# A change to a kernel

A Trainium2 kernel in raw Bass. Each change is traced through the code before it is run; then its result is given, and at the end why.

## The inputs

From the reference program:

~~~python
kernel_name = 'mk_seq_preln_d2_jaxref_r4_0c2a8e'
~~~

The reference program's inputs, by name, type and shape:

~~~text
L0_attn_hidden_states: float32 [16, 512, 256]
L0_attn_Wq: float32 [256, 256]
L0_attn_Wk: float32 [256, 256]
L0_attn_Wv: float32 [256, 256]
L0_attn_Wo: float32 [256, 256]
L0_ffn_w_gate: int32 [768, 256]
L0_ffn_w_up: int32 [768, 256]
L0_ffn_w_down: int32 [256, 768]
L1_attn_norm_g: float32 [256]
L1_attn_norm_b: float32 [256]
L1_attn_f_Win: float32 [1024, 256]
L1_attn_f_convw: float32 [512, 1, 4]
L1_attn_f_convb: float32 [512]
L1_attn_f_Wx: float32 [48, 512]
L1_attn_f_Wdt: float32 [512, 16]
L1_attn_f_bdt: float32 [512]
L1_attn_f_Alog: float32 [512, 16]
L1_attn_f_D: float32 [512]
L1_attn_f_Wout: float32 [256, 512]
L1_attn_b_Win: float32 [1024, 256]
L1_attn_b_convw: float32 [512, 1, 4]
L1_attn_b_convb: float32 [512]
L1_attn_b_Wx: float32 [48, 512]
L1_attn_b_Wdt: float32 [512, 16]
L1_attn_b_bdt: float32 [512]
L1_attn_b_Alog: float32 [512, 16]
L1_attn_b_D: float32 [512]
L1_attn_b_Wout: float32 [256, 512]
L1_ffn_w_gate: float32 [704, 256]
L1_ffn_w_up: float32 [704, 256]
L1_ffn_w_down: float32 [256, 704]
~~~

## The kernel

This version passes the check below. Parts that the changes do not touch are left out, as marked.

~~~python
from contextlib import ExitStack
import concourse.bass as bass
from concourse import mybir
ALU = mybir.AluOpType
ACT = mybir.ActivationFunctionType
AX = mybir.AxisListType
F32 = mybir.dt.float32
BF16 = mybir.dt.bfloat16
I32 = mybir.dt.int32
U32 = mybir.dt.uint32
P = 128
EPS = 1e-5
INT8_SCALE = 1.0 / 127.0
FP4_BLOCK = 16
FP4_MAX = 6.0
FP4_MIN_SCALE = 1e-12
SHRINK = 1.0 - 2.0 ** -23
HALF_GRID = 1.5 * 2.0 ** 22
EXPONENT = 0x7F800000
class Signal:
    def __init__(self, sem, per, count, idle):
        self.sem, self.per, self.count, self.idle = sem, per, count, idle
    def at(self, b, n):
        b, off = b if isinstance(b, tuple) else (b, 0)
        return b * self.per + (off * self.per + n)
    def by(self, b, n):
        if not isinstance(b, int):
            return self.sem, self.at(b, n)
        value = min(self.at(b, n), self.per * self.count) if self.per else n
        return (self.sem, value) if value > 0 else (self.idle, 1)
def moved(b, d):
    if isinstance(b, int):
        return b + d
    reg, off = b if isinstance(b, tuple) else (b, 0)
    return (reg, off + d)
def block_kernel(nc, x, Wq, Wk, Wv, Wo, l0_gate, l0_up, l0_down, norm_g, norm_b, mamba, l1_gate, l1_up, l1_down, out):
    B, T, D = x.shape
    NT = T // P
    KD = D // P
    HEADS, HD = 16, 16
    G = 4
    NG = HEADS // G
    FH = l0_gate.shape[0]
    NF = FH // P
    DI, DR = mamba[0]["Wdt"].shape
    NM = DI // P
    NS = mamba[0]["Alog"].shape[1]
    FI = l1_gate.shape[0]
    FIH = FI // 2
    NI = -(-FI // P)
    RI = FI - (NI - 1) * P
    GP = FI // 8
    TAPS = mamba[0]["convw"].shape[2]
    PAD = TAPS - 1
    SLOTS = 2 * NS * NM
    HALF = NS * NM
    HBS = 3
    EBS = 3
    QHEAD, QTAIL = 6, 3
    QOPS = QHEAD + QTAIL
    UNITS = [[(0, 0)], [(1, 0)], [(2, 0), (3, 2 * P)]]
    NU = len(UNITS)
    ORDER = (0, 2, 1, 3)
    with ExitStack() as ctx:
        def sb(name, shape, dt=F32):
            return ctx.enter_context(nc.sbuf_tensor(name, shape, dt))
        def signal(name, per=0):
            return Signal(ctx.enter_context(nc.semaphore(name)), per, B, ready)
        ready = ctx.enter_context(nc.semaphore("ready"))
        def scratch(name, cols, dt=F32):
            return nc.dram_tensor(name, (P, cols), dt, kind="Internal").ap()
# ... lines 72 to 80 left out
        Dp = sb("Dp", [P, 2, NM])
        Aneg = sb("Aneg", [P, 2, NM, NS])
        wU = sb("wU", [P, KD, DI])
        wZ = sb("wZ", [P, KD, DI])
# ... lines 85 to 99 left out
        brow = nc.dram_tensor("brow", (2, NS, T), F32, kind="Internal").ap()
# ... lines 101 to 105 left out
        def carve(arena, cols, **dims):
            v = arena[:, at[0]:at[0] + cols]
            at[0] += cols
            return v.rearrange(dims["view"], **{k: n for k, n in dims.items() if k != "view"}) if dims else v
# ... lines 110 to 115 left out
        zs = carve(arena_m, NM * T, **per_m)
        yT = carve(arena_m, NT * DI, view="p (i d) -> p i d", i=NT)
        lx, cx = [carve(arena_m, 2 * T, view="p (c t) -> p c t", c=2) for _ in range(2)]
        xTq = carve(arena_m, KD * T, view="p (k t) -> p k t", k=KD)
# ... lines 120 to 122 left out
        bS = sb("bS", [P, 2, T])
        hc = sb("hc", [P, 2, DI])
        Ct = sb("Ct", [P, 2, NT, NS])
        vx = sb("vx", [P, NT, HEADS, 2 * HD])
        arena_a = sb("arena_a", [P, 9728])
        def part(first, cols):
            return arena_a[:, first:first + cols]
        xn = part(0, NT * D).rearrange("p (i d) -> p i d", i=NT)
        on = xl = xn
# ... lines 132 to 146 left out
        NBLK = NT * D // FP4_BLOCK
# ... lines 148 to 159 left out
        psum = ctx.enter_context(nc.psum_tensor("psum", [P, 8, T], F32))
        EB = [psum[:, i, :] for i in range(EBS)]
        HT = [psum[:, EBS + i, :] for i in range(2)]
        SB = [psum[:, EBS + 2 + i, :] for i in range(3)]
        SUMS = 2
# ... lines 165 to 190 left out
        a_s_ps, a_sq = signal("a_s_ps", NG * NU * G), signal("a_sq", NG * NU * G)
        a_mask, a_av = signal("a_mask", NG * NU), signal("a_av", NG * NU)
        a_ot, a_z = signal("a_ot", NG), signal("a_z", NG)
        a_rec, a_on = signal("a_rec", NG), signal("a_on", NG)
        a_onT_ps, a_onT = signal("a_onT_ps", KD), signal("a_onT", KD)
        a_wo, a_res = signal("a_wo", 2), signal("a_res", 2)
        f_xT_ps, f_hi, f_rest, f_lo = signal("f_xT_ps", KD), signal("f_hi", KD), signal("f_rest", KD), signal("f_lo", 2)
        f_g_ps, f_gc, f_sg = signal("f_g_ps", NF), signal("f_gc", NF), signal("f_sg", 2)
        f_u_ps, f_h = signal("f_u_ps", NF), signal("f_h", NF)
        f_dn, f_out = signal("f_dn", NT), signal("f_out", 2)
        m_x = signal("m_x", 1)
        m_xT_ps, m_xT = signal("m_xT_ps", KD), signal("m_xT", KD)
        q_x, q_xq = signal("q_x", QHEAD), signal("q_xq", QTAIL)
        q_xT_ps, q_xT = signal("q_xT_ps", KD), signal("q_xT", KD)
        q_g_ps, q_gc, q_sg = signal("q_g_ps", 2 * NT), signal("q_gc", 2 * NT), signal("q_sg", NT)
        q_u_ps, q_h = signal("q_u_ps", 2 * NT), signal("q_h", 2 * NT)
        q_hx, q_hq = signal("q_hx", QHEAD * NT), signal("q_hq", QTAIL * NT)
        q_hT_ps, q_hT = signal("q_hT_ps", 2 * NT), signal("q_hT", 3 * NT)
        q_dn, q_out = signal("q_dn", NT), signal("q_out", NT)
        m_u_ps, m_up = signal("m_u_ps", 2 * NM), signal("m_up", 2 * NM)
        m_conv, m_u = signal("m_conv", 2 * PAD * NM), signal("m_u", 2)
        m_xd_ps, m_xd, m_brow = signal("m_xd_ps", 2), signal("m_xd", 2), signal("m_brow", 32)
        m_ct_ps, m_ct = signal("m_ct_ps", 2), signal("m_ct", 2)
        m_dt_ps, m_ab, m_rl = signal("m_dt_ps", 2 * NM), signal("m_ab", 2 * NM), signal("m_rl", 2 * NM)
        m_ex, m_ln = signal("m_ex", 2 * NM), signal("m_ln", 2 * NM)
        m_c1, m_c2 = signal("m_c1", 2 * NM), signal("m_c2", 2 * NM)
        m_sum, m_du, m_uD = signal("m_sum", 4 * NM), signal("m_du", 2 * NM), signal("m_uD", 2 * NM)
        m_uT_ps, m_y0 = signal("m_uT_ps", 2 * NT), signal("m_y0", 2 * NT)
        m_z_ps, m_zc, m_zs = signal("m_z_ps", 2 * NM), signal("m_zc", 2 * NM), signal("m_zs", 2)
        m_yb, m_yg = signal("m_yb", 2 * NT), signal("m_yg", 2 * NT)
        m_op, m_res = signal("m_op", 2 * NT), signal("m_res", 4)
        m_bs = [signal(f"m_bs{c}", 16 * NS) for c in range(2)]
        m_dbu, m_dA, m_scan = signal("m_dbu", SLOTS), signal("m_dA", SLOTS), signal("m_scan", SLOTS)
        m_hT = signal("m_hT", SLOTS)
        m_y, m_hc, m_yl = signal("m_y", SLOTS // 2), signal("m_hc", SLOTS // 2), signal("m_yl", SLOTS // 2)
        PLAN = {eng: [[] for _ in range(SLOTS)] for eng in ("PE", "ACT", "DVE", "POOL", "SP")}
        def row(piece, r, ahead, first=0, **slots):
            for eng, where in slots.items():
                for k, j in enumerate(where):
                    PLAN[eng][j].append((piece, r, ahead, first + k))
        for j0, r, ahead, outs, res in ((0, 1, -1, (8, 9, 10, 11), (10, 12)), (HALF, 0, 0, (74, 75, 77, 78), (76, 79))):
            row("d_turn", r, ahead, PE=[j0 + 2, j0 + 4, j0 + 5, j0 + 6])
            row("i_turn", 1 - r, 0, PE=[j0 + 3, j0 + 5, j0 + 6, j0 + 7], ACT=[j0 + 4, j0 + 6, j0 + 7, j0 + 8])
            row("d_gate", r, ahead, DVE=[j0 + 3, j0 + 5, j0 + 6, j0 + 7])
            row("d_out", r, ahead, PE=outs, DVE=res)
        UNIT = [11 + 3 * gu for gu in range(NG * NU)]
        row("a_onturn", None, 1, PE=[53, 53], ACT=[54, 54])
        row("a_wo", None, 1, PE=[55, 56], DVE=[57, 58])
        row("f_stat", None, 1, DVE=[58, 59, 59], ACT=[60])
        row("f_norm", None, 1, DVE=[61], ACT=[62])
        row("f_turn", None, 1, PE=[63, 63], ACT=[64, 64])
        row("f_rest", None, 1, DVE=[65, 65, 66, 66])
        row("f_gate", None, 1, PE=[67, 67, 68, 68, 69, 70], ACT=[68, 68, 69, 69, 70, 71])
        row("f_silu", None, 1, ACT=[70, 72])
        row("f_up", None, 1, PE=[71, 72, 73, 74, 75, 76], DVE=[73, 73, 74, 75, 76, 77])
        row("f_down", None, 1, PE=[78, 80, 82, 84], DVE=[81, 86])
        row("m_stat2", None, 1, DVE=[82, 86, 86], ACT=[87])
        row("m_norm2", None, 1, DVE=[88], ACT=[89])
        row("m_stat3", None, 1, DVE=[90, 90, 90], ACT=[91])
        row("m_norm3", None, 1, DVE=[92], ACT=[93])
        row("m_x", None, 1, POOL=[91])
        row("m_turn", None, 1, PE=[94, 94], ACT=[95, 95])
        row("q_stat", None, -1, DVE=[20, 22, 23], ACT=[26])
        row("q_norm", None, -1, DVE=[27], ACT=[63])
        row("q_quant", None, -1, DVE=[66, 67, 67, 68, 69, 70], POOL=[71, 72, 73])
        row("q_turn", None, -1, PE=[85, 85], ACT=[86, 86])
        for i in range(NT):
            j = 88 + 6 * i
            row("q_gate", None, -1, first=2 * i, PE=[j, j + 1], ACT=[j + 1, j + 2])
# ... lines 260 to 284 left out
        for j0, j, r, ahead in ((13, 30, 1, 0), (97, 107, 0, 1)):
# ... lines 286 to 290 left out
            row("p_dt", r, ahead, PE=[j + c for c in late], ACT=[j + c + 1 - r for c in late], DVE=[j + c + 2 - r for c in late],
                POOL=[j + c + 3 for c in late])
# ... lines 293 to 308 left out
        LEAVES = {
# ... lines 310 to 324 left out
        HELD = range(14, 53)
# ... lines 326 to 344 left out
        def bank(piece, r, n):
            return SB[bank_of[piece, r, n]]
        def exists(b):
            return not isinstance(b, int) or 0 <= b < B
        def take_bank(pe, b, piece, r, n):
            jobs = jobs_of[bank_of[piece, r, n]]
            at_ = [q for q, job in enumerate(jobs) if (job[0], job[1], job[3]) == (piece, r, n)][0]
            here = moved(b, -jobs[at_][2])
            for back in range(1, 4 * len(jobs)):
                turn, q = divmod(at_ - back, len(jobs))
                prev, pr, pahead, pn = jobs[q]
                pb = moved(here, turn + pahead)
                if exists(pb):
                    for sig, count in LEAVES[prev][1](pr, pn):
                        pe.wait_ge(*sig.by(pb, count))
                    return
        def side(eng, work, b, j):
            for piece, r, ahead, k in PLAN[eng][j]:
                if piece in work and exists(moved(b, ahead)):
                    work[piece](moved(b, ahead), r, k)
        def spot(b, j):
            return moved(b, j // SLOTS), j % SLOTS
        def sequences(eng, one):
            for b in (-2, -1, 0, 1):
                one(b)
            with eng.Fori(2, B - 2) as b:
                one(b)
            for b in (B - 2, B - 1, B):
                one(b)
        def apart(eng):
            eng.sem_inc(passed[eng].sem, 1)
        at[0] = 0
# ... lines 377 to 380 left out
        s_int = [carve(arena_m, NF * D) for _ in range(3)]
        s_alog = carve(arena_m, 2 * NM * NS, view="p (r m n) -> p r m n", r=2, m=NM)
        s_fp4 = [carve(arena_m, 8 * D) for _ in range(2)] + [carve(arena_m, KD * FI)]
        d_win = [carve(arena_m, KD * 2 * DI, view="p (k n) -> p k n", k=KD) for _ in range(2)]
# ... lines 385 to 393 left out
        wtmp = xnT[:, :, :].rearrange("p k t -> p (k t)")
        w_am, w_inv, w_sc = [hc[:, 0, c * NBLK:(c + 1) * NBLK] for c in range(3)]
        jobs = []
        for r in range(2):
# ... lines 398 to 427 left out
        NJ = len(jobs)
        STORES = 12
# ... lines 430 to 432 left out
        def _(sp):
            for r in range(2):
                w = mamba[r]
                sp.dma_start(s_win[r], w["Win"].rearrange("(j p) d -> p j d", p=P)).then_inc(loaded["mamba"].sem, 16)
                sp.wait_ge(zero_set.sem, 3)
                sp.dma_start(s_wx[r][0:2 * NS, :], w["Wx"][DR:DR + 2 * NS, :]).then_inc(loaded["mamba"].sem, 16)
                sp.dma_start(s_wx[r][96 + DR * r:96 + DR * (r + 1), :], w["Wx"][0:DR, :]).then_inc(loaded["mamba"].sem, 16)
                sp.dma_start(s_wdt[:, :, 96 + DR * r:96 + DR * (r + 1)],
# ... lines 441 to 474 left out
            def load_part(w, dst, b, r):
                sp.dma_start(dst, kept[f"{w}{r}"].rearrange("p (k n) -> p k n", k=dst.shape[1])).then_inc(ld_r[w].sem, 16)
            def load_u(b, r, _):
                sp.wait_ge(*m_u_ps.by(moved(b, r - 1), NM * (2 - r)))
                load_part("U", wU[:, :, :], b, r)
            def load_z(b, r, _):
                sp.wait_ge(*m_z_ps.by(moved(b, r - 1), NM * (2 - r)))
                load_part("Z", wZ[:, :, :], b, r)
            def load_x(b, r, _):
                sp.wait_ge(*m_xd_ps.by(moved(b, r - 1), 2 - r))
                load_part("X", wX[:, :, :], b, r)
            def load_o(b, r, _):
                sp.wait_ge(*m_op.by(moved(b, r - 1), NT * (2 - r)))
                load_part("O", wO[:, :, :], b, r)
            def load_attn(b, _, __):
                sp.wait_ge(*q_u_ps.by(moved(b, -3), 2 * NT))
                apart(sp)
                sp.wait_ge(*f_dn.by(moved(b, -1), NT))
                for dst, w in ((wq, Wq), (wk, Wk), (wv, Wv), (wo, Wo)):
                    sp.dma_start(dst, w.rearrange("(k p) n -> p k n", p=P)).then_inc(ld_attn.sem, 16)
            def load_g0(b, _, __):
                sp.wait_ge(*q_dn.by(moved(b, -3), NT))
                apart(sp)
                sp.wait_ge(*f_u_ps.by(moved(b, -1), NF))
                sp.dma_start(wA[:, :], kept["A0"]).then_inc(ld_g0.sem, 16)
            def load_d0(b, _, __):
                sp.wait_ge(*a_wo.by(b, 2))
                sp.dma_start(wB[:, 0:NF * D], kept["B0"]).then_inc(ld_d0.sem, 16)
            def load_d1(b, _, __):
                sp.wait_ge(*f_u_ps.by(moved(b, 2), NF))
                apart(sp)
                sp.wait_ge(*q_dn.by(moved(b, -1), NT))
                sp.dma_start(wA[:, 0:(NI - 1) * D], kept["A1"][:, 0:(NI - 1) * D]).then_inc(ld_d1.sem, 16)
                sp.dma_start(wA[0:RI, (NI - 1) * D:NI * D], kept["A1"][0:RI, (NI - 1) * D:NI * D]).then_inc(ld_d1.sem, 16)
            def load_g1(b, _, __):
                sp.wait_ge(*f_dn.by(moved(b, 2), NT))
                apart(sp)
                sp.wait_ge(*q_u_ps.by(moved(b, -1), 2 * NT))
                sp.dma_start(wB[:, :], kept["B1"]).then_inc(ld_g1.sem, 16)
            def load_in(b, _, __):
                which = index(b)
                sp.wait_ge(*m_x.by(moved(b, -1), 1))
                sp.dma_start(xA[:, :, :], x_v[which]).then_inc(x_in.sem, 16)
            def store(b, _, __):
                which = index(b)
                sp.wait_ge(*q_out.by(b, NT))
                sp.dma_start(y_v[which], xF[:, :, :]).then_inc(y_out.sem, 16)
            def index(b):
                return b[0] + b[1] if isinstance(b, tuple) else b
            def keep_rows(b, r, _):
                sp.wait_ge(*m_xd.by(b, r + 1))
                sp.dma_start(brow[r], xd[0:NS, :]).then_inc(m_brow.sem, 16)
            work = {"l_U": load_u, "l_Z": load_z, "l_X": load_x, "l_O": load_o, "l_attn": load_attn, "l_g0": load_g0, "l_d0": load_d0,
                    "l_d1": load_d1, "l_g1": load_g1, "l_x": load_in, "store": store, "p_rows": keep_rows}
            def spread_b(b, s):
                r, n = divmod(s, NS)
                if n == 0:
                    sp.wait_ge(*m_brow.by(b, 16 * (r + 1)))
                    apart(sp)
                sp.wait_ge(*m_dbu.by(b, NM * (s - 1)))
                sp.dma_start(bS[:, s % 2, :], brow[r, n:n + 1, :].to_broadcast([P, T])).then_inc(m_bs[s % 2].sem, 16)
            def one(b):
                for j in range(SLOTS):
                    side("SP", work, b, j)
                    sb_, jb = spot(b, j + 7)
                    if jb % NM == 0 and exists(sb_):
                        spread_b(sb_, jb // NM)
# ... lines 542 to 544 left out
        def _(pool):
# ... lines 546 to 555 left out
            def causal_mask(b, _, gu):
                pool.wait_ge(*a_sq.by(b, G * (gu + 1)))
                apart(pool)
                blocks = len(UNITS[gu % NU])
                v = asq[:, gu % 2, :, :].rearrange("p j (c t) -> p j c t", c=2)[:, :, 0:blocks, 0:P]
                pool.affine_select(out=v, in_=v, compare_op=ALU.is_ge, fill=0.0, base=0,
                                   pattern=[[0, G], [0, blocks], [1, P]], channel_multiplier=-1).then_inc(a_mask.sem, 1)
            def quantise_tail(x, tmp, scale, b, head, head_done, done, first, k):
                nblk = x.shape[-1] // FP4_BLOCK
                xb = x.rearrange("p (k c) -> p k c", c=FP4_BLOCK)
                if k == 0:
                    pool.wait_ge(*head.by(b, head_done))
                    pool.tensor_tensor(x, x, tmp, ALU.add).then_inc(done.sem, 1)
                elif k == 1:
                    pool.wait_ge(*done.by(b, first + 1))
# ... lines 571 to 575 left out
            def fp4_hidden(b, _, k):
                i, k = divmod(k, QTAIL)
                quantise_tail(h1[:, i, :], magic[i % 2], fsc[i % 2], b, q_hx, QHEAD * (i + 1), q_hq, QTAIL * i, k)
            def fp4_input(b, _, k):
                quantise_tail(xq_flat, magic_x, fsx, b, q_x, QHEAD, q_xq, 0, k)
            def stream(b, _, __):
                pool.wait_ge(*ln_out[2].by(b, NT))
                pool.wait_ge(*m_res.by(moved(b, -1), 2))
                pool.tensor_tensor(xL[:, :, :], xA[:, :, :], xl, ALU.add).then_inc(m_x.sem, 1)
            def softplus_sum(b, r, m):
                q = NM * r + m
                pool.wait_ge(*m_ln.by(b, q + 1))
                pool.wait_ge(*m_rl.by(b, q + 1))
                pool.tensor_tensor(dt[r][:, m, :], dt[r][:, m, :], lx[:, m % 2, :], ALU.add).then_inc(m_sum.sem, 1)
                pool.wait_ge(*m_sum.by(b, 2 * q + 1))
                pool.wait_ge(*m_c2.by(b, q + 1))
                pool.tensor_tensor(dt[r][:, m, :], dt[r][:, m, :], cx[:, m % 2, :], ALU.add).then_inc(m_sum.sem, 1)
                pool.wait_ge(*m_sum.by(b, 2 * q + 2))
                pool.tensor_tensor(du[r][:, m, :], dt[r][:, m, :], u[:, m, :], ALU.mult).then_inc(m_du.sem, 1)
            work = {"a_mask": causal_mask, "q_quant": fp4_input, "q_htail": fp4_hidden, "m_x": stream, "p_dt": softplus_sum}
            def inflow(b, j):
                s, m = divmod(j, NM)
                r, n = divmod(s, NS)
                if m == 0:
                    before = s - HBS if s >= HBS else min(s - 2, -1)
                    pool.wait_ge(*m_hT.by(b, NT * (before + 1)))
                    pool.wait_ge(*m_bs[s % 2].by(b, 16 * (s // 2 + 1)))
                if n == 0:
                    pool.wait_ge(*m_du.by(b, NM * r + m + 1))
                pool.tensor_tensor(hb[s % HBS][:, m, :], bS[:, s % 2, :], du[r][:, m, :], ALU.mult).then_inc(m_dbu.sem, 1)
            def add_last(b, c):
                s, i = divmod(c, 2)
                r, n = divmod(s, NS)
                pool.wait_ge(*m_hc.by(b, c + 1))
                if n == 0:
                    pool.wait_ge(*m_y0.by(b, NT * r + 2 + i + 1))
                else:
                    pool.wait_ge(*m_yl.by(b, c - 1))
                pool.tensor_tensor(yT[:, 2 + i, :], yT[:, 2 + i, :], hc[:, i, :], ALU.add).then_inc(m_yl.sem, 1)
            def one(b):
                for j in range(SLOTS):
                    ab, ja = spot(b, j + 3)
                    if exists(ab):
                        inflow(ab, ja)
                    if j % 2:
                        lb, jl = spot(b, j - 7)
                        if exists(lb):
                            add_last(lb, jl // 2)
                    side("POOL", work, b, j)
            sequences(pool, one)
        @block.scalar
        def _(act):
            act.wait_ge(loaded["small"].sem, 16 * small_loads)
            act.activation(Aneg[:, :, :, :], s_alog, ACT.Exp).then_inc(a_neg.sem, 1)
            act.wait_ge(a_neg.sem, 1)
            act.activation(Aneg[:, :, :, :], Aneg[:, :, :, :], ACT.Copy, scale=-1.0).then_inc(a_neg.sem, 1)
            for n in range(1, NJ, 2):
                _, srcs, dst, w = jobs[n]
                act.wait_ge(setup_ps.sem, n + 1)
                src = psum[0:dst.shape[0], n % 8, 0:len(srcs) * w]
                if len(dst.shape) == 3:
                    src = src.rearrange("p (j q) -> p j q", j=len(srcs))
                act.copy(dst, src).then_inc(setup_act.sem, 1)
            act.wait_ge(setup_dve.sem, (NJ + 1) // 2)
            act.wait_ge(stored.sem, 16 * (STORES + 1))
            def exponentials():
                act.preload_act_table_set("natural_log_exp_and_others")
            def root(b, n, k):
                if k:
                    return
                act.wait_ge(*ln_stat[n].by(b, 2 * NT + 1))
                act.activation(lnv[:, n, :], ve[:, n, :], ACT.Ln).then_inc(ln_root[n].sem, 1)
                act.wait_ge(*ln_root[n].by(b, 1))
                act.activation(r0[:, n], lnv[:, n, :], ACT.Exp, scale=-0.5).then_inc(ln_root[n].sem, 1)
            def norm(b, n, src, dst):
                act.wait_ge(*ln_scale[n].by(b, 4))
                for i in range(NT):
                    act.activation(dst[:, i, :], src[:, i, :], ACT.Identity, scale=rstd[:, n, i:i + 1],
                                   bias=shift[:, n, i:i + 1]).then_inc(ln_out[n].sem, 1)
            def attn_turn(b, _, k):
                act.wait_ge(*a_xT_ps.by(b, k + 1))
                act.copy(xT[:, k, :], bank("a_turn", None, k)).then_inc(a_xT.sem, 1)
            def attn_k(b, _, k):
                act.wait_ge(*a_k_ps.by(b, k + 1))
                act.copy(kT[:, k, :], bank("a_k", None, k)).then_inc(a_kc.sem, 1)
            def attn_q(b, _, h):
                act.wait_ge(*a_q_ps.by(b, h + 1))
                if h:
                    act.copy(qraw[:, :], bank("a_q", None, h)).then_inc(a_qr.sem, 1)
                    return
                for j in range(G):
                    act.activation(qm[:, j, :], bank("a_q", None, h), ACT.Copy, scale=qmask[:, j:j + 1]).then_inc(a_qa.sem, 1)
            def attn_qmask(b, _, j):
                act.wait_ge(*a_s_ps.by(b, NG * NU * G // 2 - G + j + 1))
                act.wait_ge(*a_qr.by(b, 1))
                act.activation(qm[:, j, :], qraw[:, :], ACT.Copy, scale=qmask[:, j:j + 1]).then_inc(a_qa.sem, 1)
            def square(b, _, w):
                gu, j = divmod(w, G)
                if j == 0 and gu >= 2:
                    act.wait_ge(*a_av.by(b, gu - 1))
                elif w == 0:
                    act.wait_ge(*q_dn.by(moved(b, -3), NT))
                n = T if gu % NU == 0 else 3 * P
                act.wait_ge(*a_s_ps.by(b, w + 1))
                act.activation(asq[:, gu % 2, j, 0:n], bank("a_score", None, w)[:, 0:n], ACT.Square).then_inc(a_sq.sem, 1)
            def attn_sums(b, _, g):
                act.wait_ge(*a_av.by(b, NU * (g + 1)))
                act.wait_ge(*a_z.by(b, g))
                act.activation(oT, SB[SUMS], ACT.Identity, bias=epsrow[:, 0:1]).then_inc(a_ot.sem, 1)
            def attn_onturn(b, _, k):
                act.wait_ge(*a_onT_ps.by(b, k + 1))
                act.copy(xT[:, k, :], bank("a_onturn", None, k)).then_inc(a_onT.sem, 1)
            def ffn_turn(b, _, k):
                act.wait_ge(*f_xT_ps.by(b, k + 1))
                act.copy(xparts[:, 0, k, :], bank("f_turn", None, k)).then_inc(f_hi.sem, 1)
            def ffn_gate(b, _, m):
                act.wait_ge(*f_g_ps.by(b, m + 1))
                act.copy(hT[:, m, :], bank("f_gate", None, m)).then_inc(f_gc.sem, 1)
            def ffn_silu(b, _, c):
                act.wait_ge(*f_gc.by(b, 3 * (c + 1)))
                v = hT[:, 3 * c:3 * c + 3, :]
                act.activation(v, v, ACT.Silu, scale=INT8_SCALE).then_inc(f_sg.sem, 1)
                exponentials()
            def mamba_turn(b, _, k):
                act.wait_ge(*m_xT_ps.by(b, k + 1))
                act.activation(xnT[:, k, :], bank("m_turn", None, k), ACT.Identity, scale=ng[:, k:k + 1],
                               bias=nb[:, k:k + 1]).then_inc(m_xT.sem, 1)
            def fp4_turn(b, _, k):
                act.wait_ge(*q_xT_ps.by(b, k + 1))
                act.copy(xTq[:, k, :], bank("q_turn", None, k)).then_inc(q_xT.sem, 1)
            def fp4_gate(b, _, w):
                i, c = divmod(w, 2)
                act.wait_ge(*q_g_ps.by(b, w + 1))
                act.copy(h1[:, i, c * FIH:(c + 1) * FIH], bank("q_gate", None, w)[:, 0:FIH]).then_inc(q_gc.sem, 1)
            def fp4_silu(b, _, i):
                act.wait_ge(*q_gc.by(b, 2 * i + 2))
                act.activation(h1[:, i, :], h1[:, i, :], ACT.Silu).then_inc(q_sg.sem, 1)
                exponentials()
            def fp4_hturn(b, _, k):
                i, c = divmod(k, 2)
                v, src = slice(i * P, (i + 1) * P), bank("q_hturn", None, k)
                act.wait_ge(*q_hT_ps.by(b, k + 1))
                if c == 0:
                    act.copy(hqT[:, 0:4, v], src.rearrange("p (k t) -> p k t", k=4)).then_inc(q_hT.sem, 1)
                else:
                    act.copy(hqT[:, 4, v], src[:, 0:P]).then_inc(q_hT.sem, 1)
                    act.copy(hqT[0:RI, 5, v], src[0:RI, P:2 * P]).then_inc(q_hT.sem, 1)
            def project(b, r, m):
                q = NM * r + m
                act.wait_ge(*m_u_ps.by(b, q + 1))
                if m == 0:
                    act.wait_ge(*m_uT_ps.by(moved(b, r - 1), NT * (2 - r)))
                src = bank("p_in", r, m)
                src = src[:, ::-1] if r else src
                act.activation(u[:, m, :], src, ACT.Identity, scale=convw[:, r, m, PAD:PAD + 1],
                               bias=convb[:, r, m:m + 1]).then_inc(m_up.sem, 1)
            def convolved(b, r, _):
                act.wait_ge(*m_conv.by(b, PAD * NM * (r + 1)))
                act.activation(u, u, ACT.Silu).then_inc(m_u.sem, 1)
                exponentials()
            def low_rank(b, r, k):
                if k:
                    return
                act.wait_ge(*m_xd_ps.by(b, r + 1))
                act.wait_ge(*m_dt_ps.by(moved(b, r - 1), NM * (2 - r)))
                act.wait_ge(*m_brow.by(moved(b, r - 1), 16 * (2 - r)))
                act.copy(xd[:, :], bank("p_x", r, 0)).then_inc(m_xd.sem, 1)
# ... lines 743 to 754 left out
            def skip(b, r, m):
                q = NM * r + m
                act.wait_ge(*m_du.by(b, q + 1))
                act.activation(u[:, m, :], u[:, m, :], ACT.Copy, scale=Dp[:, r, m:m + 1]).then_inc(m_uD.sem, 1)
            def first_term(b, r, i):
                act.wait_ge(*m_yb.by(moved(b, r - 1), NT * (1 - r) + i + 1))
                act.wait_ge(*m_uT_ps.by(b, NT * r + i + 1))
                act.copy(yT[:, i, :], bank("i_turn", r, i)).then_inc(m_y0.sem, 1)
            def gate(b, r, m):
                act.wait_ge(*m_z_ps.by(b, NM * r + m + 1))
                act.wait_ge(*m_op.by(moved(b, r - 1), NT * (2 - r)))
                act.copy(zs[:, m, :], bank("z_in", r, m)).then_inc(m_zc.sem, 1)
            def gate_silu(b, r, _):
                act.wait_ge(*m_zc.by(b, NM * (r + 1)))
                act.activation(zs, zs, ACT.Silu).then_inc(m_zs.sem, 1)
                exponentials()
            work = {"a_stat": lambda b, r, k: root(b, 0, k), "f_stat": lambda b, r, k: root(b, 1, k), "m_stat2": lambda b, r, k: root(b, 2, k),
                    "m_stat3": lambda b, r, k: root(b, 3, k), "q_stat": lambda b, r, k: root(b, 4, k),
                    "a_norm": lambda b, r, k: norm(b, 0, xA, xn), "f_norm": lambda b, r, k: norm(b, 1, xA, xn),
                    "m_norm2": lambda b, r, k: norm(b, 2, xA, xl), "m_norm3": lambda b, r, k: norm(b, 3, xl, xnm),
                    "q_norm": lambda b, r, k: norm(b, 4, xF, xq), "a_qmask": attn_qmask,
                    "a_turn": attn_turn, "a_k": attn_k, "a_q": attn_q, "a_score": square, "a_sums": attn_sums, "a_onturn": attn_onturn,
                    "f_turn": ffn_turn, "f_gate": ffn_gate, "f_silu": ffn_silu, "m_turn": mamba_turn,
                    "q_turn": fp4_turn, "q_gate": fp4_gate, "q_silu": fp4_silu, "q_hturn": fp4_hturn,
                    "p_in": project, "p_silu": convolved, "p_x": low_rank, "p_dt": softplus, "p_du": skip, "i_turn": first_term,
                    "z_in": gate, "z_silu": gate_silu}
            def decay(b, j):
                s, m = divmod(j, NM)
                r, n = divmod(s, NS)
                if n == 0:
                    act.wait_ge(*m_sum.by(b, 2 * (NM * r + m + 1)))
                act.wait_ge(*m_scan.by(b, j - 2 if j >= EBS else (j - 1 if j < 2 else -2)))
                act.activation(EB[j % EBS], dt[r][:, m, :], ACT.Exp, scale=Aneg[:, r, m, n:n + 1]).then_inc(m_dA.sem, 1)
            def weigh_last(b, c):
                s, i = divmod(c, 2)
                r, n = divmod(s, NS)
                act.wait_ge(*m_hT.by(b, NT * s + 2 * i + 2))
                act.wait_ge(*m_yl.by(b, c - 1))
                act.activation(hc[:, i, :], HT[1], ACT.Copy, scale=Ct[:, r, 2 + i, n:n + 1]).then_inc(m_hc.sem, 1)
            def one(b):
                for j in range(SLOTS):
                    eb, je = spot(b, j + 2)
                    if exists(eb):
                        decay(eb, je)
                    if j % 2 == 0:
                        wb, jw = spot(b, j - 6)
                        if exists(wb):
                            weigh_last(wb, jw // 2)
                    side("ACT", work, b, j)
            exponentials()
            sequences(act, one)
        @block.vector
        def _(dve):
            dve.wait_ge(const_set.sem, 2)
            dve.tensor_reduce(epsrow[:, :], ident[:, :].rearrange("p (c d) -> p c d", c=G)[:, :, HD:2 * HD], AX.XY,
                              ALU.add).then_inc(const_set.sem, 1)
            for j in range(G):
                dve.tensor_reduce(qmask[:, j:j + 1],
                                  ident[:, :].rearrange("p (h c) -> p h c", h=2)[:, :, HD * j:HD * (j + 1)], AX.XY,
                                  ALU.add).then_inc(const_set.sem, 1)
            dve.wait_ge(const_set.sem, 3 + G)
            dve.tensor_scalar(epsrow[:, :], epsrow[:, :], EPS, None, ALU.mult).then_inc(const_set.sem, 1)
            dve.tensor_scalar(qmask[:, :], qmask[:, :], HD ** -0.5, None, ALU.mult).then_inc(const_set.sem, 1)
            def quantise(x, tmp, amax, scale, inv, b, done, first, k):
                rows, cols = x.shape[0], x.shape[-1]
                nblk = cols // FP4_BLOCK
                xb = x.rearrange("p (k c) -> p k c", c=FP4_BLOCK)
                a, s, v = amax[0:rows, 0:nblk], scale[0:rows, 0:nblk], inv[0:rows, 0:nblk]
                if k:
                    dve.wait_ge(*done.by(b, first + k))
                if k == 0:
                    ins = dve.tensor_reduce(a, xb, AX.X, ALU.max, apply_absolute_value=True)
# ... lines 827 to 837 left out
                elif k == 6:
                    ins = dve.tensor_tensor(x, x, tmp, ALU.add)
                elif k == 7:
                    ins = dve.tensor_tensor(x, x, tmp, ALU.subtract)
# ... lines 842 to 867 left out
            def norm_stat(n, b, src, k):
# ... lines 869 to 873 left out
                for i in range(NT):
                    dve.wait_ge(*st.by(b, i + 1))
                    apart(dve)
                    dve.bn_aggr(mv[:, n, i, :], stats[:, n, i, :]).then_inc(st.sem, 1)
                dve.wait_ge(*st.by(b, 2 * NT))
                dve.tensor_scalar(ve[:, n, :], mv[:, n, :, 1], EPS, None, ALU.add).then_inc(st.sem, 1)
            def norm(n, b):
                rt, o = ln_root[n], ln_scale[n]
# ... lines 882 to 885 left out
                dve.wait_ge(*o.by(b, 2))
                dve.scalar_tensor_tensor(rstd[:, n, :], nq[:, n, :], 1.5, r0[:, n], ALU.add, ALU.mult).then_inc(o.sem, 1)
                dve.wait_ge(*o.by(b, 3))
                dve.scalar_tensor_tensor(shift[:, n, :], mv[:, n, :, 0], -1.0, rstd[:, n, :], ALU.mult, ALU.mult).then_inc(o.sem, 1)
            def pair(v, p):
                return v[:, 2 * p:2 * p + 2, :]
            def attn_stat(b, _, k):
                if k == 0:
                    dve.wait_ge(*x_in.by(b, 16))
                norm_stat(0, b, xA, k)
            def attn_v(b, _, p):
                dve.wait_ge(*a_v_ps.by(b, p + 1))
                dve.tensor_copy(vx[:, 2 * p:2 * p + 2, :, 0:HD],
                                bank("a_v", None, p).rearrange("p (i h d) -> p i h d", i=2, h=HEADS)).then_inc(a_vc.sem, 1)
            def attn_divide(b, _, g):
                o = SB[SUMS].rearrange("p (i j c) -> p i j c", i=NT, j=G)
                dve.wait_ge(*a_z.by(b, g + 1))
                dve.reciprocal(rz[:, :, :], o[:, :, :, HD]).then_inc(a_rec.sem, 1)
                dve.wait_ge(*a_rec.by(b, g + 1))
                dve.tensor_tensor(on[:, :, g * G * HD:(g + 1) * G * HD].rearrange("p i (j c) -> p i j c", j=G), o[:, :, :, 0:HD],
                                  rz[:, :, :].unsqueeze(3).to_broadcast([P, NT, G, HD]), ALU.mult).then_inc(a_on.sem, 1)
            def attn_res(b, _, p):
                dve.wait_ge(*a_wo.by(b, p + 1))
                dve.tensor_tensor(pair(xA, p), bank("a_wo", None, p).rearrange("p (i d) -> p i d", i=2), pair(xA, p),
                                  ALU.add).then_inc(a_res.sem, 1)
            def ffn_stat(b, _, k):
                if k < 2:
                    dve.wait_ge(*a_res.by(b, k + 1))
                norm_stat(1, b, xA, k)
# ... lines 915 to 924 left out
            def ffn_hidden(b, _, m):
                dve.wait_ge(*f_sg.by(b, m // 3 + 1))
                dve.wait_ge(*f_u_ps.by(b, m + 1))
                dve.scalar_tensor_tensor(hT[:, m, :], bank("f_up", None, m), INT8_SCALE, hT[:, m, :], ALU.mult,
                                         ALU.mult).then_inc(f_h.sem, 1)
            def ffn_res(b, _, p):
                dve.wait_ge(*f_dn.by(b, 2 * p + 2))
                x_p = pair(xA, p).rearrange("p i d -> p (i d)")
                dve.scalar_tensor_tensor(x_p, bank("f_down", None, p), INT8_SCALE, x_p, ALU.mult, ALU.add).then_inc(f_out.sem, 1)
            def mamba_stat2(b, _, k):
                if k < 2:
                    dve.wait_ge(*f_out.by(b, k + 1))
                norm_stat(2, b, xA, k)
            def mamba_stat3(b, _, k):
                if k < 2:
                    dve.wait_ge(*ln_out[2].by(b, 2 * (k + 1)))
                norm_stat(3, b, xl, k)
            def fp4_stat(b, _, k):
                if k < 2:
                    dve.wait_ge(*m_res.by(b, 2 + k + 1))
                norm_stat(4, b, xF, k)
            def fp4_quant(b, _, k):
                if k == 0:
                    dve.wait_ge(*ln_out[4].by(b, NT))
                quantise(xq_flat, magic_x, am, fsx, finv, b, q_x, 0, k)
            def fp4_hidden(b, _, w):
                i, c = divmod(w, 2)
                v = h1[:, i, c * FIH:(c + 1) * FIH]
                dve.wait_ge(*q_sg.by(b, i + 1))
                dve.wait_ge(*q_u_ps.by(b, w + 1))
                dve.tensor_tensor(v, bank("q_up", None, w)[:, 0:FIH], v, ALU.mult).then_inc(q_h.sem, 1)
            def fp4_hquant(b, _, k):
                i, k = divmod(k, QHEAD)
                if k == 0:
                    dve.wait_ge(*q_h.by(b, 2 * i + 2))
                if k == 1 and i >= 2:
                    dve.wait_ge(*q_hq.by(b, QTAIL * (i - 1)))
                quantise(h1[:, i, :], magic[i % 2], am, fsc[i % 2], finv, b, q_hx, QHEAD * i, k)
            def fp4_res(b, _, i):
                dve.wait_ge(*q_dn.by(b, i + 1))
                dve.tensor_tensor(xF[:, i, :], bank("q_down", None, i)[:, 0:D], xF[:, i, :], ALU.add).then_inc(q_out.sem, 1)
            def convolve(b, r, k):
                m, tap = divmod(k, PAD)
# ... lines 968 to 974 left out
                dve.scalar_tensor_tensor(u[:, m, late:T], src[:, 0:T - late], convw[:, r, m, tap:tap + 1], u[:, m, late:T],
                                         ALU.mult, ALU.add).then_inc(m_conv.sem, 1)
            def turn_c(b, r, _):
                dve.wait_ge(*m_ct_ps.by(b, r + 1))
                dve.tensor_copy(Ct[:, r, :, :], bank("p_c", r, 0).rearrange("p (i c) -> p i c", i=NT)[:, :, NS:2 * NS]).then_inc(m_ct.sem, 1)
            def softplus_rest(b, r, m):
                q, c = NM * r + m, m % 2
                dve.wait_ge(*m_ln.by(b, q + 1))
                if m >= 2:
                    dve.wait_ge(*m_sum.by(b, 2 * q - 2))
                src = bank("p_dt", r, m)
                dve.tensor_scalar(cx[:, c, :], src, 1.0, -1.0, ALU.add, ALU.add).then_inc(m_c1.sem, 1)
                dve.wait_ge(*m_c1.by(b, q + 1))
                dve.tensor_tensor(cx[:, c, :], src, cx[:, c, :], ALU.subtract).then_inc(m_c2.sem, 1)
            def gate(b, r, i):
                dve.wait_ge(*m_yb.by(b, NT * r + i + 1))
                dve.wait_ge(*m_zs.by(b, r + 1))
                src = bank("d_turn", r, i).rearrange("p (m t) -> p m t", m=NM)
                q = NT - 1 - i if r else i
                v = zs[:, :, q * P:(q + 1) * P]
                dve.tensor_tensor(v, src[:, :, ::-1] if r else src, v, ALU.mult).then_inc(m_yg.sem, 1)
            def residual(b, r, p):
                dve.wait_ge(*m_op.by(b, NT * r + 2 * (p + 1)))
                if r:
                    dve.wait_ge(*y_out.by(moved(b, -1), 16))
                else:
                    dve.wait_ge(*m_x.by(b, 1))
                dst, old = (xF, xM) if r else (xM, xL)
                dve.tensor_tensor(pair(dst, p), bank("d_out", r, p).rearrange("p (i d) -> p i d", i=2), pair(old, p),
                                  ALU.add).then_inc(m_res.sem, 1)
            work = {"a_stat": attn_stat, "a_norm": lambda b, _, k: norm(0, b), "a_v": attn_v, "a_sums": attn_divide,
                    "a_wo": attn_res, "f_stat": ffn_stat, "f_norm": lambda b, _, k: norm(1, b), "f_rest": ffn_rest,
# ... lines 1007 to 1011 left out
            def scan(b, j):
                s, m = divmod(j, NM)
                v = hb[s % HBS][:, m, :]
                dve.wait_ge(*m_dbu.by(b, j + 1))
                dve.wait_ge(*m_dA.by(b, j + 1))
                dve.tensor_tensor_scan(v, EB[j % EBS], v, 0.0, ALU.mult, ALU.add).then_inc(m_scan.sem, 1)
            def add_state(b, c):
                s, i = divmod(c, 2)
                r, n = divmod(s, NS)
                dve.wait_ge(*m_hT.by(b, NT * s + 2 * i + 1))
                if n == 0:
                    dve.wait_ge(*m_y0.by(b, NT * r + i + 1))
                else:
                    dve.wait_ge(*m_y.by(b, c - 1))
                dve.scalar_tensor_tensor(yT[:, i, :], HT[0], Ct[:, r, i, n:n + 1], yT[:, i, :], ALU.mult,
                                         ALU.add).then_inc(m_y.sem, 1)
            def one(b):
                for j in range(SLOTS):
                    if exists(b):
                        scan(b, j)
                    if j % 2:
                        yb, jy = spot(b, j - 5)
                        if exists(yb):
                            add_state(yb, jy // 2)
                    side("DVE", work, b, j)
            sequences(dve, one)
        @block.tensor
        def _(pe):
# ... lines 1040 to 1054 left out
            def to_features(b, piece, src, k, done):
                take_bank(pe, b, piece, None, k)
                for i in range(NT):
                    ins = pe.transpose(bank(piece, None, k)[:, i * P:(i + 1) * P], src[:, i, k * P:(k + 1) * P], ident[:, :])
                ins.then_inc(done.sem, 1)
            def to_tokens(b, piece, src, w, p, done):
                take_bank(pe, b, piece, None, p)
                for i in (2 * p, 2 * p + 1):
                    for k in range(KD):
                        ins = pe.matmul(bank(piece, None, p)[:, (i % 2) * D:(i % 2 + 1) * D], src[:, k, i * P:(i + 1) * P], w[:, k, :],
                                        start=(k == 0), stop=(k == KD - 1))
                ins.then_inc(done.sem, 1)
            def attn_turn(b, _, k):
                pe.wait_ge(*ln_out[0].by(b, NT))
                to_features(b, "a_turn", xn, k, a_xT_ps)
            def attn_k(b, _, m):
                pe.wait_ge(*ld_attn.by(b, 64))
                pe.wait_ge(*a_xT.by(b, KD))
                take_bank(pe, b, "a_k", None, m)
                for k in range(KD):
                    ins = pe.matmul(bank("a_k", None, m), wk[:, k, m * P:(m + 1) * P], xT[:, k, :], start=(k == 0), stop=(k == KD - 1))
                ins.then_inc(a_k_ps.sem, 1)
            def attn_v(b, _, p):
                to_tokens(b, "a_v", xT, wv, p, a_v_ps)
            def attn_q(b, _, m):
                take_bank(pe, b, "a_q", None, m)
                for k in range(KD):
                    ins = pe.matmul(bank("a_q", None, m), wq[:, k, m * P:(m + 1) * P], xT[:, k, :], start=(k == 0), stop=(k == KD - 1))
                ins.then_inc(a_q_ps.sem, 1)
# ... lines 1084 to 1110 left out
            def turn_sums(b, _, g):
                pe.wait_ge(*a_ot.by(b, g + 1))
                for i in range(NT):
                    ins = pe.transpose(SB[SUMS][:, i * P:(i + 1) * P], oT[:, i * P:(i + 1) * P], ident[:, :])
                ins.then_inc(a_z.sem, 1)
            def attn_onturn(b, _, k):
                pe.wait_ge(*a_on.by(b, NG))
                to_features(b, "a_onturn", on, k, a_onT_ps)
            def attn_out(b, _, p):
                pe.wait_ge(*a_onT.by(b, KD))
                to_tokens(b, "a_wo", xT, wo, p, a_wo)
            def ffn_turn(b, _, k):
                pe.wait_ge(*ln_out[1].by(b, NT))
                to_features(b, "f_turn", xn, k, f_xT_ps)
            def int8_product(b, piece, w, m, done):
                pe.wait_ge(*ld_g0.by(b, 16))
                pe.wait_ge(*f_lo.by(b, 2))
                take_bank(pe, b, piece, None, m)
                for k in range(KD):
                    for c in range(3):
                        ins = pe.matmul(bank(piece, None, m), w[:, k, m * P:(m + 1) * P], xparts[:, c, k, :], start=(k == 0 and c == 0),
                                        stop=(k == KD - 1 and c == 2))
                ins.then_inc(done.sem, 1)
            def ffn_gate(b, _, m):
                int8_product(b, "f_gate", gT0, m, f_g_ps)
            def ffn_up(b, _, m):
                int8_product(b, "f_up", uT0, m, f_u_ps)
            def ffn_down(b, _, i):
                pe.wait_ge(*ld_d0.by(b, 16))
                pe.wait_ge(*f_h.by(b, NF))
                if i % 2 == 0:
                    take_bank(pe, b, "f_down", None, i // 2)
                for m in range(NF):
                    ins = pe.matmul(bank("f_down", None, i // 2)[:, (i % 2) * D:(i % 2 + 1) * D], hT[:, m, i * P:(i + 1) * P], dT0[:, m, :],
                                    start=(m == 0), stop=(m == NF - 1))
                ins.then_inc(f_dn.sem, 1)
            def mamba_turn(b, _, k):
                pe.wait_ge(*ln_out[3].by(b, NT))
                to_features(b, "m_turn", xnm, k, m_xT_ps)
            def fp4_turn(b, _, k):
                pe.wait_ge(*q_xq.by(b, QTAIL))
                to_features(b, "q_turn", xq, k, q_xT_ps)
            def fp4_product(b, piece, w_, w, done):
                i, c = divmod(w, 2)
                pe.wait_ge(*ld_g1.by(b, 16))
                pe.wait_ge(*q_xT.by(b, KD))
                take_bank(pe, b, piece, None, w)
                for k in range(KD):
                    ins = pe.matmul(bank(piece, None, w)[:, 0:FIH], xTq[:, k, i * P:(i + 1) * P], w_[:, k, c * FIH:(c + 1) * FIH],
                                    start=(k == 0), stop=(k == KD - 1))
                ins.then_inc(done.sem, 1)
            def fp4_gate(b, _, w):
                fp4_product(b, "q_gate", gT1, w, q_g_ps)
            def fp4_up(b, _, w):
                fp4_product(b, "q_up", uT1, w, q_u_ps)
            def fp4_hturn(b, _, k):
# ... lines 1167 to 1170 left out
                for q in range(4 * c, min(4 * c + 4, NI)):
                    n = P if q < NI - 1 else RI
                    if n < P:
                        apart(pe)
                    ins = pe.transpose(to[0:n, (q % 4) * P:(q % 4 + 1) * P], h1[:, i, q * P:q * P + n], ident[:, :])
                ins.then_inc(q_hT_ps.sem, 1)
            def fp4_down(b, _, i):
                pe.wait_ge(*ld_d1.by(b, 32))
                pe.wait_ge(*q_hT.by(b, 3 * (i + 1)))
                take_bank(pe, b, "q_down", None, i)
                for k in range(NI):
                    n = P if k < NI - 1 else RI
                    ins = pe.matmul(bank("q_down", None, i)[:, 0:D], hqT[0:n, k, i * P:(i + 1) * P], dT1[0:n, k, :], start=(k == 0),
                                    stop=(k == NI - 1))
                ins.then_inc(q_dn.sem, 1)
            def project_u(b, r, m):
                pe.wait_ge(*m_xT.by(b, KD))
                pe.wait_ge(*ld_r["U"].by(b, 16 * (r + 1)))
                take_bank(pe, b, "p_in", r, m)
                for k in range(KD):
                    ins = pe.matmul(bank("p_in", r, m), wU[:, k, m * P:(m + 1) * P], xnT[:, k, :], start=(k == 0), stop=(k == KD - 1))
                ins.then_inc(m_u_ps.sem, 1)
            def project_z(b, r, m):
                pe.wait_ge(*m_xT.by(b, KD))
                pe.wait_ge(*ld_r["Z"].by(b, 16 * (r + 1)))
                take_bank(pe, b, "z_in", r, m)
                for k in range(KD):
                    ins = pe.matmul(bank("z_in", r, m), wZ[:, k, m * P:(m + 1) * P], xnT[:, k, :], start=(k == 0), stop=(k == KD - 1))
                ins.then_inc(m_z_ps.sem, 1)
            def low_rank(b, r, h):
                if h == 0:
                    pe.wait_ge(*m_u.by(b, r + 1))
                    pe.wait_ge(*ld_r["X"].by(b, 16 * (r + 1)))
                    take_bank(pe, b, "p_x", r, 0)
                for m in (2 * h, 2 * h + 1):
                    ins = pe.matmul(bank("p_x", r, 0), wX[:, m, :], u[:, m, :], start=(m == 0), stop=(m == NM - 1))
                if h:
                    ins.then_inc(m_xd_ps.sem, 1)
            def turn_c(b, r, _):
                pe.wait_ge(*m_xd.by(b, r + 1))
                take_bank(pe, b, "p_c", r, 0)
                for i in range(NT):
                    ins = pe.transpose(bank("p_c", r, 0)[:, i * P:(i + 1) * P], xd[:, i * P:(i + 1) * P], ident[:, :])
                ins.then_inc(m_ct_ps.sem, 1)
            def step_sizes(b, r, m):
                take_bank(pe, b, "p_dt", r, m)
                pe.matmul(bank("p_dt", r, m), wdtT[:, m * P:(m + 1) * P], xd[:, :], start=True, stop=True).then_inc(m_dt_ps.sem, 1)
            def first_term(b, r, i):
                pe.wait_ge(*m_uD.by(b, NM * (r + 1)))
                take_bank(pe, b, "i_turn", r, i)
                for m in range(NM):
                    ins = pe.transpose(bank("i_turn", r, i)[:, m * P:(m + 1) * P], u[:, m, i * P:(i + 1) * P], ident[:, :])
                ins.then_inc(m_uT_ps.sem, 1)
            def turn_back(b, r, i):
                if i < 2:
                    pe.wait_ge(*m_y.by(b, 2 * (NS * (r + 1) - 1) + i + 1))
                else:
                    pe.wait_ge(*m_yl.by(b, 2 * (NS * (r + 1) - 1) + i - 1))
                take_bank(pe, b, "d_turn", r, i)
                for m in range(NM):
                    ins = pe.transpose(bank("d_turn", r, i)[:, m * P:(m + 1) * P], yT[:, i, m * P:(m + 1) * P], ident[:, :])
                ins.then_inc(m_yb.sem, 1)
            def project_out(b, r, i):
                pe.wait_ge(*ld_r["O"].by(b, 16 * (r + 1)))
                pe.wait_ge(*m_yg.by(b, NT * (r + 1)))
                if i % 2 == 0:
                    take_bank(pe, b, "d_out", r, i // 2)
                for m in range(NM):
                    ins = pe.matmul(bank("d_out", r, i // 2)[:, (i % 2) * D:(i % 2 + 1) * D], zs[:, m, i * P:(i + 1) * P], wO[:, m, :],
                                    start=(m == 0), stop=(m == NM - 1))
                ins.then_inc(m_op.sem, 1)
            work = {"a_turn": attn_turn, "a_k": attn_k, "a_v": attn_v, "a_q": attn_q, "a_score": score, "a_weigh": weigh, "a_sums": turn_sums,
                    "a_onturn": attn_onturn, "a_wo": attn_out, "f_turn": ffn_turn, "f_gate": ffn_gate, "f_up": ffn_up, "f_down": ffn_down,
                    "m_turn": mamba_turn, "q_turn": fp4_turn, "q_gate": fp4_gate, "q_up": fp4_up, "q_hturn": fp4_hturn, "q_down": fp4_down,
                    "p_in": project_u, "z_in": project_z, "p_x": low_rank, "p_c": turn_c, "p_dt": step_sizes,
                    "i_turn": first_term, "d_turn": turn_back, "d_out": project_out}
            def turn_state(b, c):
                s, pos = divmod(c, NT)
                i = ORDER[pos]
                pe.wait_ge(*m_scan.by(b, NM * (s + 1)))
                if pos % 2 == 0:
                    pe.wait_ge(*m_y.by(b, c // 2))
                else:
                    pe.wait_ge(*m_hc.by(b, c // 2))
                for m in range(NM):
                    ins = pe.transpose(HT[pos % 2][:, m * P:(m + 1) * P], hb[s % HBS][:, m, i * P:(i + 1) * P], ident[:, :])
                ins.then_inc(m_hT.sem, 1)
            def one(b):
                for j in range(SLOTS):
                    tb, jt = spot(b, j - 4)
                    if exists(tb):
                        turn_state(tb, jt)
                    side("PE", work, b, j)
            sequences(pe, one)
_MAMBA = ["Win", "convw", "convb", "Wx", "Wdt", "bdt", "Alog", "D", "Wout"]
_INS = (["L0_attn_hidden_states", "L0_attn_Wq", "L0_attn_Wk", "L0_attn_Wv", "L0_attn_Wo",
# ... lines 1267 to 1269 left out
def kernel(**inputs):
# ... lines 1271 to 1276 left out
    for name in _INS:
        a = _np.ascontiguousarray(inputs[name])
        arrays[f"in_{name}"] = a
        ap[name] = nc.dram_tensor(f"in_{name}", a.shape, _mybir.dt.from_np(a.dtype), kind="ExternalInput").ap()
    x = inputs["L0_attn_hidden_states"]
    out = nc.dram_tensor("out_0", tuple(x.shape), _mybir.dt.from_np(_np.dtype("float32")), kind="ExternalOutput").ap()
# ... lines 1283 to 1287 left out
~~~

## The check

Each version is built for the chip and then run in the instruction-level simulator with its race detector on. The run must end, and the outputs must be finite and agree with the reference within bounds. A version can fail by a data race, a semaphore race, a deadlock, NaN or inf, wrong values, a read of memory that it has not written, or a refusal by the build. The simulator fills memory that was never written with NaN and refuses most reads of bytes that still belong to an earlier tile.

## Change 1, to the kernel above

~~~diff
--- before.py
+++ after.py
@@ -222,7 +222,7 @@
         m_bs = [signal(f"m_bs{c}", 16 * NS) for c in range(2)]
         m_dbu, m_dA, m_scan = signal("m_dbu", SLOTS), signal("m_dA", SLOTS), signal("m_scan", SLOTS)
         m_hT = signal("m_hT", SLOTS)
-        m_y, m_hc, m_yl = signal("m_y", SLOTS // 2), signal("m_hc", SLOTS // 2), signal("m_yl", SLOTS // 2)
+        m_y, m_hc, m_yl = signal("m_y", SLOTS // 2), signal("m_hc", SLOTS // 2), signal("m_yl", 16 * SLOTS // 2)
         PLAN = {eng: [[] for _ in range(SLOTS)] for eng in ("PE", "ACT", "DVE", "POOL", "SP")}
         def row(piece, r, ahead, first=0, **slots):
             for eng, where in slots.items():
@@ -610,8 +610,9 @@
                 if n == 0:
                     pool.wait_ge(*m_y0.by(b, NT * r + 2 + i + 1))
                 else:
-                    pool.wait_ge(*m_yl.by(b, c - 1))
-                pool.tensor_tensor(yT[:, 2 + i, :], yT[:, 2 + i, :], hc[:, i, :], ALU.add).then_inc(m_yl.sem, 1)
+                    pool.wait_ge(*m_yl.by(b, 16 * (c - 1)))
+                apart(pool)
+                pool.dma_start(yT[:, 2 + i, :], hc[:, i, :], accum_op=ALU.add).then_inc(m_yl.sem, 16)
             def one(b):
                 for j in range(SLOTS):
                     ab, ja = spot(b, j + 3)
@@ -789,7 +790,7 @@
                 s, i = divmod(c, 2)
                 r, n = divmod(s, NS)
                 act.wait_ge(*m_hT.by(b, NT * s + 2 * i + 2))
-                act.wait_ge(*m_yl.by(b, c - 1))
+                act.wait_ge(*m_yl.by(b, 16 * (c - 1)))
                 act.activation(hc[:, i, :], HT[1], ACT.Copy, scale=Ct[:, r, 2 + i, n:n + 1]).then_inc(m_hc.sem, 1)
             def one(b):
                 for j in range(SLOTS):
@@ -1225,7 +1226,7 @@
                 if i < 2:
                     pe.wait_ge(*m_y.by(b, 2 * (NS * (r + 1) - 1) + i + 1))
                 else:
-                    pe.wait_ge(*m_yl.by(b, 2 * (NS * (r + 1) - 1) + i - 1))
+                    pe.wait_ge(*m_yl.by(b, 16 * (2 * (NS * (r + 1) - 1) + i - 1)))
                 take_bank(pe, b, "d_turn", r, i)
                 for m in range(NM):
                     ins = pe.transpose(bank("d_turn", r, i)[:, m * P:(m + 1) * P], yT[:, i, m * P:(m + 1) * P], ident[:, :])
~~~

### Trace

**1. The hunks.**
- `m_yl` gets `per = 16 * SLOTS // 2`, parsed as `(16 * SLOTS) // 2`, in place of `SLOTS // 2`.
- `add_last` (POOL): the wait becomes `16 * (c - 1)`. `apart(pool)` is added. The `tensor_tensor` on `yT[:, 2 + i, :]` becomes an accumulating `dma_start` from `hc[:, i, :]` that raises `m_yl` by 16.
- `weigh_last` (ACT): the wait before the write of `hc[:, i, :]` becomes `16 * (c - 1)`.
- `turn_back` (PE): the wait for rows 2 and 3 of `yT` is scaled by 16.

**2. Operands of the DMA.** Is the accumulate legal on this queue? Source and destination are SBUF slices of 128 partitions by DI columns, in `hc` (F32 by default of `sb`) and in `yT` (carved from `arena_m`, whose dtype line is left out). The Trainium skill's DMA page ties accumulation during DMA to GpSimd's software descriptor path, and `pool.dma_start` is on it. Neither operand is in PSUM. No refusal is seen.

**3. Counts.** Each sequence has SLOTS/2 values of `c`, each adding 16, so it adds 8·SLOTS, which equals `per`. For c = 0 in sequence 0, `at` gives -16, and `by` turns that into `(self.idle, 1)`. For c = 1 it gives 0, again idle. For c = 2 it gives 16, for c = 3 it gives 32. In sequence 1, c = 0 waits for per - 16 in ACT. The arithmetic agrees with 16 per DMA, and the three printed waiters are all scaled. Whether a left-out line also uses `m_yl` is not visible.

**4. Source bytes.** Can the DMA read `hc` before it is written? `pool.wait_ge(*m_hc.by(b, c + 1))` stands in front of it, and ACT raises `m_hc` on the activation that writes `hc[:, i, :]`. This order holds. `apart` is a `sem_inc` on `passed[eng]` and touches no data.

**5. How many of these DMAs can be in flight?** For c = 0 POOL waits for `m_hc` 1 and `m_y0`, then issues DMA 0 into `yT[:, 2, :]`. For c = 1 ACT needs `m_hT` and `m_yl` at 0, so it writes `hc[:, 1, :]` without needing DMA 0. POOL then waits for `m_hc` 2 and `m_y0` (n is still 0) and issues DMA 1 into `yT[:, 3, :]`. Nothing makes it wait for DMA 0. Two DMAs are outstanding on the one semaphore.

**6. What does the wait for 16 prove?** At c = 2 ACT waits for `m_yl` >= 16 before overwriting `hc[:, 0, :]`, the source of DMA 0. With DMAs 0 and 1 issued, the possible total is 32. The DMA page says the engines finish independently, each posting a +1, and that with two DMAs sharing one semaphore a later DMA's increments can fill the count of the earlier one. It advises one semaphore per in-flight slot. So 16 can be reached by, for example, 8 increments of each, or by DMA 1 alone. Before the change POOL's adds each raised the signal by 1 on completion; that pairing does not carry over to DMA completions.

**7. Does another line close it?** ACT's `m_hT` wait for s = 1 concerns the transposes, and reaches back through `m_scan` and `m_hc`, not to the completion of DMA 0. POOL issue order does not give completion order: the same page says two DMAs through one engine are not ordered. In `spread_b` the alternate buffers do have separate signals, `m_bs[s % 2]`; `m_yl` is one signal for both `i`. The question stays open as a fault.

**8. Middle and last trips.** At a later c both DMA c-2 and DMA c-1 may be outstanding when 16(c-1) is awaited, so the ambiguity recurs. In `turn_back` with i = 2 the target is 16 short of the direction's end while the final DMA may already be issued, so PE could read `yT[:, 2, :]` early. With i = 3 the target covers every DMA of that direction.

**9. Consequences in memory.** An early pass lets ACT overwrite `hc[:, 0, :]` under DMA 0, and lets DMA 2 read-modify-write `yT[:, 2, :]` beside DMA 0. The page warns that an addition can be lost there. These data hazards follow from the ambiguous wait.

**10. Weighing.** Counts, operands and the source's readiness hold, so deadlock and refusal are less likely. The first fault met is the wait for 16 at c = 2, which increments of two unordered DMAs can satisfy. It is a property of the program, not of one schedule. A semaphore race is forecast ahead of the resulting data race on `hc` and `yT`.

Verdict before the run: it fails with a semaphore race (chance of passing: 6 in 100).

### Result

The version failed with a semaphore race.

~~~text
SemaphoreRace: Activation (I-4614) waits for semaphore $236 m_yl >= 16, which can be met by Pool (I-898) (incremented it to 16) and also by Pool (I-906) (incremented it to 32): on hardware the wait may pass after either.
~~~

## Trying a fix

Steps 5 and 6 found this: Activation (I-4614) is `weigh_last` at c = 2; Pool (I-898) and (I-906) are DMAs 0 and 1, raising `m_yl` to 16 and 32. `add_last` must wait for `16 * c`, including n = 0, ordering every increment without another semaphore.

~~~diff
--- before.py
+++ after.py
@@ -610,6 +610,5 @@
                 if n == 0:
                     pool.wait_ge(*m_y0.by(b, NT * r + 2 + i + 1))
-                else:
-                    pool.wait_ge(*m_yl.by(b, 16 * (c - 1)))
+                pool.wait_ge(*m_yl.by(b, 16 * c))
                 apart(pool)
                 pool.dma_start(yT[:, 2 + i, :], hc[:, i, :], accum_op=ALU.add).then_inc(m_yl.sem, 16)
~~~

DMA c now starts after all 16 * c earlier increments, so its own come after those counted by the waits in `weigh_last` and `turn_back`. Row reuse is ordered too. The wait needs only DMAs already issued, so no cycle appears. The sequence edge is covered, since c = 0 asks for the previous total. The remaining risk is a left-out user of `m_yl` or a hidden fault around the accumulating DMA. Chance of passing: 84 in 100.

The patched version passed the check.

The run confirms that the wait for `16 * c` in `add_last` closes the fault; the patched version was not run on a chip. It adds more order than needed: DMAs c and c - 1 touch different rows of `hc` and `yT`, yet no longer overlap. The cause's "`add_last` must wait" is too strong: one signal per `i`, as in `m_bs[s % 2]`, also gives an exact count.

## Why change 1 failed

A wait for a count proves a DMA's completion if any increment it does not count is ordered after the wait or after the increments it does count. The message states the failure of this, and the DMA page of the Trainium skill gives the reason: engines finish independently, so two DMAs in flight can fill each other's count. Before the change, each Pool `tensor_tensor` added 1 on completion in a strict FIFO queue.

By that page a chip is exposed too: ACT could overwrite `hc[:, 0, :]` under a running DMA, and a second accumulate could lose an addition (not run).

The trace in hindsight. The forecast of the trace was right. Steps 5 and 6 decided it. One example in step 6 does not fit the DMA page: both DMAs run on the same 16 engines, and an engine's increment lands only after every earlier write of that engine, so the count does not reach 16 by DMA 1 alone. The mixed example, 8 increments of each, stands and is enough. The recount of step 3 holds: `per` is 8·SLOTS. So does that of step 8: `turn_back` with i = 2 waits for 16 less than its direction's end, which is 32·NS for r = 0. That early read and the data hazards of step 9 were not reported. In the patched version the last DMA of a direction starts only after that lower count is reached, so the wait with i = 2 is exact. The passing run settles that the build accepts the accumulate. Step 2 left the dtype of `arena_m` open, on a left-out line.

To carry over. When a compute instruction is replaced by a DMA, list which DMAs can be outstanding on its semaphore at each wait. If a wait for one can be met while a later one is already issued on the same semaphore, scaling the counts by 16 is not enough: each in-flight slot needs its own semaphore, or the wait has to count the later DMA as well, or the later DMA has to be issued after that wait or after the full count that the wait asks for.
